# A change to a kernel

A Trainium2 kernel in raw Bass. Each change is traced through the code before it is run; then its result is given, and at the end why.

## The inputs

From the reference program:

~~~python
kernel_name = 'mk_sandwich_d2_jaxref_r8_45d5af'
~~~

The reference program's inputs, by name, type and shape:

~~~text
L0_attn_x: float32 [1, 2048, 256]
L0_attn_W_d_q: float32 [85, 256]
L0_attn_b_d_q: float32 [85]
L0_attn_q_norm_g: float32 [85]
L0_attn_q_norm_b: float32 [85]
L0_attn_W_u_q: float32 [256, 85]
L0_attn_b_u_q: float32 [256]
L0_attn_W_d_kv: float32 [136, 256]
L0_attn_b_d_kv: float32 [136]
L0_attn_kv_norm_g: float32 [128]
L0_attn_kv_norm_b: float32 [128]
L0_attn_W_u_kv: float32 [384, 128]
L0_attn_b_u_kv: float32 [384]
L0_attn_W_o: float32 [256, 256]
L0_attn_b_o: float32 [256]
L0_ffn_w_gate: int8 [256, 1024]
L0_ffn_w_up: int8 [256, 1024]
L0_ffn_w_down: int8 [1024, 256]
L0_ffn_s_gate: float32 [1024]
L0_ffn_s_up: float32 [1024]
L0_ffn_s_down: float32 [256]
L1_attn_w_qkv: float32 [768, 256]
L1_attn_b_qkv: float32 [768]
L1_attn_w_out: float32 [256, 256]
L1_attn_b_out: float32 [256]
L1_ffn_w_gate: int8 [256, 1024]
L1_ffn_w_up: int8 [256, 1024]
L1_ffn_w_down: int8 [1024, 256]
L1_ffn_s_gate: float32 [1024]
L1_ffn_s_up: float32 [1024]
L1_ffn_s_down: float32 [256]
~~~

## The kernel

This version passes the check below. Parts that the changes do not touch are left out, as marked.

~~~python
from contextlib import ExitStack
from collections import namedtuple
import numpy as np
import concourse.bass as bass
from concourse import mybir
ALU = mybir.AluOpType
ACT = mybir.ActivationFunctionType
AX = mybir.AxisListType
F32 = mybir.dt.float32
BF16 = mybir.dt.bfloat16
F16 = mybir.dt.float16
I8 = mybir.dt.int8
P = 128
T = 2048
C = 256
NT = T // P
KC = C // P
H = 16
DH = C // H
DQ = C // 3
DKV = C // 2
DN = DH // 2
DR = DH // 2
INTER = 1024
NI = INTER // P
EPS = 1e-5
CH = 512
NCH = T // CH
TPC = CH // P
HG = 4
NG = H // HG
Q_PARTS = (0, 0, 1, 1, 0, 2)
K_PARTS = (0, 1, 0, 1, 2, 0)
NSTACK = DH * len(Q_PARTS)
NM = 3
KROWS = NSTACK + NM
VW = DH + 1
MASKED = -3.0e38
SCALE = 1.0 / DH ** 0.5
COLS = {"q_g": 0, "q_b": 1, "kv_g": 2, "kv_b": 3, "b_uq": 4, "b_uq_swap": 6, "b_kn": 8, "b_kr": 9,
        "b_qk1": 10, "s_gate": (14, 30), "s_up": (22, 38),
        "cos": 46, "sin": 48}
NCOLS = 50
ROWS = {"b_down": (0, DQ + DKV), "b_v": ((213, 256), (725, 256)), "b_o": ((469, 256), (981, 256)),
        "s_down": ((1237, 256), (1493, 256)), "cos": (1749, 256), "sin": (2005, 256)}
NROWS = 2261
RING = 3
SLOTS = 3
PE_LAT, SEM_NS, DVE_NS, LOAD_NS = 130, 60, 66, 20000
LEAD = 50
Step = namedtuple("Step", "kind n g Q h r c kt off first last hp ring k j sel", defaults=(None,) * 14)
def plan_attention():
# ... lines 53 to 69 left out
    while yt < n_steps:
# ... lines 71 to 90 left out
        _, ready, kind = min(ready_now) if ready_now else min(cand, key=lambda x: (x[1], x[0]))
        pe = max(pe, ready)
        if kind == "S":
# ... lines 94 to 100 left out
            s_done += width // P
            last = si == len(s_units) or s_units[si][0] != n
            order.append(Step("S", n, g, Q, h=h, r=r, c=c, last=last, ring=ring))
            ring += 1
            if last:
# ... lines 106 to 108 left out
        elif kind == "MT":
# ... lines 110 to 112 left out
            ring_free[ring % RING] = dve + SEM_NS
            order.append(Step("MT", mt, g, Q, ring=ring))
            ring += 1
            m_rows[mt] = dve + 2800
            mt += 1
        elif kind == "YT":
# ... lines 119 to 121 left out
            ring_free[ring % RING] = dve + SEM_NS
            order.append(Step("YT", yt, g, Q, ring=ring))
            ring += 1
            yt += 1
        elif kind == "T":
# ... lines 127 to 133 left out
            pair_free[k % 2] = act + SEM_NS
            last = i == len(kts[n]) - 1 and hp == 1
            order.append(Step("T", n, g, Q, kt=kt, off=off, hp=hp, k=k, j=ti // 2, first=diag, last=last))
            k += 1
            if hp == 1:
# ... lines 139 to 146 left out
        else:
# ... lines 148 to 152 left out
            pe += 4 * (CH - off) / 2.4 * 1.08
            last = i == len(kts[n]) - 1
            order.append(Step("PV", n, g, Q, kt=kt, off=off, first=i == 0, last=last, j=pi,
                              sel=sel_used if diag else None))
            if last:
                act = max(act, pe + PE_LAT) + 480
# ... lines 159 to 161 left out
def build_program(nc, D, out):
    STEPS, ORDER = plan_attention()
    NSTEP = len(STEPS)
    RING_N = sum(1 for o in ORDER if o.ring is not None)
    T_N = sum(1 for o in ORDER if o.kind == "T")
    PV_N = sum(1 for o in ORDER if o.kind == "PV")
    SEL_N = max(o.sel for o in ORDER if o.kind == "PV" and o.sel is not None)
    MT_RING = {o.n: o.ring for o in ORDER if o.kind == "MT"}
    YT_RING = {o.n: o.ring for o in ORDER if o.kind == "YT"}
    LAST_T = {o.g: o.k for o in ORDER if o.kind == "T"}
    LAST_PV = {o.g: o.j for o in ORDER if o.kind == "PV"}
    with ExitStack() as ctx:
        def sb(name, shape, dt):
            return ctx.enter_context(nc.sbuf_tensor(name, shape, dt))
        def sem(name):
            return ctx.enter_context(nc.semaphore(name))
        X = sb("X", [P, NT, C], F32)
# ... lines 179 to 181 left out
        region_p = sb("region_p", [P, SLOTS * HG * CH], F32)
        q_stack = sb("q_stack", [P, 2, HG, T], BF16)
        k_stack = sb("k_stack", [P, 2, HG, T], BF16)
        w_attn = sb("w_attn", [P, 2048], F32)
        w_ffn = sb("w_ffn", [P, 3 * KC * INTER], BF16)
# ... lines 187 to 195 left out
        y_chunk = sb("y_chunk", [P, 2, CH], F32)
        m_tile = sb("m_tile", [P, 2, HG * TPC, NCH], F32)
        neg_max = sb("neg_max", [P, 2, HG * TPC], F32)
        m_rem = sb("m_rem", [P, 2, HG * TPC], F32)
# ... lines 200 to 207 left out
        ps = ctx.enter_context(nc.psum_tensor("ps", [P, 8, 512], F32))
        XT = region_a[:].rearrange("p (k t) -> p k t", k=KC)
        Y = region_a[:].rearrange("p (i c) -> p i c", i=NT)
        x16 = region_a[:].bitcast(F16).rearrange("p (s k t) -> p s k t", s=2, k=KC)
        V = region_v[:].rearrange("p (i c) -> p i c", i=NT)
        v_stage = region_vst[:].rearrange("p (b i h w) -> p b i h w", b=2, i=NT, h=HG)
        probs = region_p[:].rearrange("p (s h q) -> p s h q", s=SLOTS, h=HG)
        A = region_p[:, 0:NT * C].rearrange("p (i c) -> p i c", i=NT)
        c_down = region_p[:, 0:NT * (DQ + DKV)].rearrange("p (i c) -> p i c", i=NT)
        q_flat = q_stack[:].rearrange("p b h t -> p (b h t)").bitcast(F32)
        cq_t, ckv_t = (q_flat[:, i * T:(i + 1) * T] for i in (2, 3))
        y_t = q_flat[:, 0:2 * CH].rearrange("p (b k t) -> p b k t", b=2, k=KC * 2)
        gate_r = region_v[:, 0:2 * CH].rearrange("p (s t) -> p s t", s=2)
        fuse_r = region_v[:, 2 * CH:5 * CH].rearrange("p (s t) -> p s t", s=3)
        frem_r = region_v[:, 5 * CH:8 * CH].rearrange("p (s t) -> p s t", s=3)
        flo_r = region_vst[:, 0:3 * CH // 2].bitcast(BF16).rearrange("p (s t) -> p s t", s=3)
        fuse_hi = fuse_r.bitcast(BF16).rearrange("p s (t two) -> p s t two", two=2)[:, :, :, 1]
        frem_hi = frem_r.bitcast(BF16).rearrange("p s (t two) -> p s t two", two=2)[:, :, :, 1]
        w_down = w_attn[:, 0:KC * 213].rearrange("p (k c) -> p k c", k=KC)
        w_kr = w_attn[:, 426:426 + KC * DR].rearrange("p (k c) -> p k c", k=KC)
        w_uq = w_attn[0:DQ, 506:762]
        w_uq_swap = w_attn[0:DQ, 762:1018]
        w_kn = w_attn[:, 1018:1146]
        w_v0 = w_attn[:, 1146:1402]
        w_qkv = w_attn[:, 0:KC * 3 * C].rearrange("p (k c) -> p k c", k=KC)
        w_o = w_attn[:, 1536:2048].rearrange("p (k c) -> p k c", k=KC)
        w_gate, w_up = (w_ffn[:, i * KC * INTER:(i + 1) * KC * INTER].rearrange("p (k c) -> p k c", k=KC)
                        for i in range(2))
        w_dn = w_ffn[:, 2 * KC * INTER:].rearrange("p (k c) -> p k c", k=NI)
        psT = ps[:, 0:4, :].rearrange("p (b h) q -> p b h q", b=2)
        RING0, PV_BANK = 4, 7
        def col(name, width=1, n=P, layer=None, at=0):
            c = COLS[name] if layer is None else COLS[name][layer]
            return cols[0:n, c + at:c + at + width]
        def row(name, layer=None):
            a, n = ROWS[name] if layer is None else ROWS[name][layer]
            return rows[:, a:a + n]
        consts_in = sem("consts_in")
        x_in = [sem(f"x_in{i}") for i in range(4)]
        w_in = [sem(f"w_in{L}") for L in range(2)]
        wraw_in = [sem(f"wraw_in{L}") for L in range(2)]
        wffn_done = [sem(f"wffn_done{L}") for L in range(2)]
        setup_done = sem("setup_done")
        ones_done = sem("ones_done")
        out_stored = sem("out_stored")
        def Sems(stage, *names):
            return namedtuple(stage, names)(*[sem(f"{stage}_{n}") for n in names])
        TURN_IN = ("stats_done", "std_done", "rstd_done", "normed", "added")
        TURN_OUT = ("stats2", "var2", "std2", "rstd2", "xhat", "tpose", "moved_a", "moved_v")
        turn = [Sems(f"turn{k}", *(TURN_IN if k > 0 else ()), *(TURN_OUT if k < 4 else ())) for k in range(5)]
        SPLIT = ("u_ps", "val", "hi", "rem", "mid", "lo", "v_ps", "v_sb")
        proj = [Sems("proj0", *SPLIT, "rot", "down_ps", "down_sb", "stat", "var", "std", "rstd", "z", "zt_ps", "zq_sb",
                     "zkv_sb"), Sems("proj1", *SPLIT)]
        parts_stored = [[sem(f"parts_stored{L}{b}") for b in range(3)] for L in range(2)]
        stack_in = [[sem(f"stack{L}{b}") for b in range(2)] for L in range(2)]
        s = Sems("att", "ring_filled", "ring_free", "negmax", "mparts", "t_filled", "exp_done", "selected",
                 "pv_done", "y_evac", "rcp", "v_staged", "v_ones")
        mrows_in = [sem(f"mrows_in{i}") for i in range(2)]
        MROWS_N = 16 * HG * (NSTEP // 2)
        oproj = [Sems(f"oproj{L}", "yt_ps", "yt_sb", "o_ps", "o_sb", "st") for L in range(2)]
        ffn = [Sems(f"ffn{L}", "gu_ps", "gate", "fuse", "rem", "lo", "down", "evac", "st") for L in range(2)]
        UNITS = [
            [("kr", 0, c) for c in range(NCH)] + [("q", 0, c) for c in range(NCH)]
            + [("kn", 0, c) for c in range(NCH)] + [("q", 1, c) for c in range(NCH)],
            [("qk", m, c) for m in (0, 2, 1, 3) for c in range(NCH)],
        ]
        NU = 16
        VU = NT // 2
        EARLY = (12, 8)
        def v_after(L, u):
            if u < EARLY[L]:
                return range(0)
            n = VU // (NU - EARLY[L])
            return range((u - EARLY[L]) * n, (u - EARLY[L] + 1) * n)
        part_dram = {"q": D["q_parts"], "kn": D["kn_parts"], "kr": D["kr_parts"]}
        def unit_rows(L, u):
            kind, m, c = UNITS[L][u]
            return DR if kind == "kr" else P
        def unit_dram(L, u):
            kind, m, c = UNITS[L][u]
            if kind == "qk":
                t, m = (D["q_parts"], m) if m < 2 else (D["k_parts"], m - 2)
            else:
                t = part_dram[kind]
            n = unit_rows(L, u)
            return t[:, m * P:m * P + n, c * CH:(c + 1) * CH].rearrange("s r t -> r s t")
        block = ctx.enter_context(nc.Block())
        @block.sync
        def _(sp):
            xin = D["x"].rearrange("(i p) c -> p i c", p=P)
            for g in range(4):
                sp.dma_start(X[:, 4 * g:4 * g + 4, :], xin[:, 4 * g:4 * g + 4, :]).then_inc(x_in[g], 16)
            for L in range(2):
                def stack_dmas(g):
                    b = g % 2
                    hs = slice(g * HG * DH, (g + 1) * HG * DH)
                    dmas = []
                    for k, part in enumerate(Q_PARTS):
                        dmas.append((q_stack[DH * k:DH * (k + 1), b, :, :],
                                     D["q_parts"][part, hs, :].rearrange("(h d) t -> d h t", h=HG)))
                    for k, part in enumerate(K_PARTS):
                        if L == 0:
                            src = D["kn_parts"][part, g * HG * DN:(g + 1) * HG * DN, :]
                            dmas.append((k_stack[DH * k:DH * k + DN, b, :, :], src.rearrange("(h d) t -> d h t", h=HG)))
                            if g < 2:
                                dmas.append((k_stack[DH * k + DN:DH * (k + 1), b, :, :],
                                             D["kr_parts"][part, :, :].rearrange("d (o t) -> d o t", o=1)
                                             .broadcast_to([DR, HG, T])))
                        else:
                            dmas.append((k_stack[DH * k:DH * (k + 1), b, :, :],
                                         D["k_parts"][part, hs, :].rearrange("(h d) t -> d h t", h=HG)))
                    return dmas
                def load(b, dma):
                    sp.dma_start(dma[0], dma[1]).then_inc(stack_in[L][b], 16)
                stack0 = stack_dmas(0)
                for u in range(NU):
                    sp.wait_ge(proj[L].lo, u + 1)
                    n = unit_rows(L, u)
                    sp.dma_start(unit_dram(L, u), parts[0:n, u % 3, :, :]).then_inc(parts_stored[L][u % 3], 16)
                    if u == EARLY[L]:
                        for b in range(3):
                            sp.wait_ge(parts_stored[L][b], 16 * ((EARLY[L] - b + 2) // 3))
                    if u >= EARLY[L]:
                        for dma in stack0[:-(-len(stack_dmas(0)) // (NU - EARLY[L]))]:
                            load(0, dma)
                            stack0.remove(dma)
                if L == 0:
                    sp.wait_ge(proj[L].v_ps, VU)
                for dma in stack_dmas(1):
                    load(1, dma)
                for b in range(3):
                    sp.wait_ge(parts_stored[L][b], 16 * ((NU - b + 2) // 3))
                queue = []
                for o in ORDER:
                    if o.kind == "MT":
                        sp.wait_ge(s.ring_free, L * RING_N + o.ring + 1)
                        for h in range(HG):
                            dst = q_stack[NSTACK:KROWS, o.g % 2, h, o.Q * CH:(o.Q + 1) * CH].rearrange(
                                "m (r t) -> m r t", r=TPC)
                            src = m_rows[h * NM * TPC:(h + 1) * NM * TPC, o.n % 2, :]
                            sp.dma_start(dst, src).then_inc(mrows_in[o.n % 2], 16)
                    if o.kind == "T" and o.k == LAST_T[o.g] and o.g + 2 < NG:
                        sp.wait_ge(s.t_filled, L * T_N + o.k + 1)
                        queue = [(o.g % 2, dma) for dma in stack_dmas(o.g + 2)]
                    elif queue and o.kind == "T":
                        load(*queue.pop(0))
            for g in range(4):
                sp.wait_ge(turn[4].added, 4 * g + 4)
                sp.dma_start(out.rearrange("(i p) c -> p i c", p=P)[:, 4 * g:4 * g + 4, :],
                             X[:, 4 * g:4 * g + 4, :]).then_inc(out_stored, 16)
            sp.wait_ge(out_stored, 64)
        @block.gpsimd
        def _(pool):
            def load_weights(L):
                if L == 0:
                    pool.dma_start(w_down, D["w_down"]).then_inc(w_in[0], 16)
                    pool.dma_start(w_kr, D["w_kr"]).then_inc(w_in[0], 16)
                    pool.dma_start(w_uq, D["w_uq"]).then_inc(w_in[0], 16)
                    pool.dma_start(w_uq_swap, D["w_uq_swap"]).then_inc(w_in[0], 16)
                    pool.dma_start(w_kn, D["w_kn"]).then_inc(w_in[0], 16)
                    pool.dma_start(w_v0, D["w_v0"]).then_inc(w_in[0], 16)
                else:
                    pool.wait_ge(oproj[0].o_ps, NT // 2)
                    pool.dma_start(w_qkv, D["w_qkv"]).then_inc(w_in[1], 16)
                pool.dma_start(w_o, D["w_o"][L]).then_inc(w_in[L], 16)
            def load_ffn(L):
                if L == 1:
                    pool.wait_ge(wffn_done[0], 3)
                raw = w_raw[:].bitcast(mybir.dt.int32).rearrange("p (s c) -> p s c", s=3)
                for s, name in enumerate(("w_gate", "w_up", "w_dn")):
                    pool.dma_start(raw[:, s, :], D[name][L]).then_inc(wraw_in[L], 16)
            pool.dma_start(cols[:], D["cols"]).then_inc(consts_in, 16)
            pool.dma_start(rows[:], D["rows"].broadcast_to([P, NROWS])).then_inc(consts_in, 16)
            pool.dma_start(ident[:], D["ident"]).then_inc(consts_in, 16)
            pool.dma_start(ident_bf[:], D["ident_bf"]).then_inc(consts_in, 16)
            pool.dma_start(causal[:], D["causal"]).then_inc(consts_in, 16)
            load_weights(0)
            load_ffn(0)
            nc.gpsimd.memset(k_stack[NSTACK:KROWS, :, :, :], 1.0).then_inc(ones_done, 1)
            pool.wait_ge(ones_done, 1)
            def split_lo(L, u):
                n = unit_rows(L, u)
                pool.wait_ge(proj[L].mid, u + 1)
                nc.gpsimd.tensor_tensor(parts[0:n, u % 3, 2, :], rem[0:n, u % 2, :], parts[0:n, u % 3, 1, :],
                                        ALU.subtract).then_inc(proj[L].lo, 1)
            def add_residual(k, i):
                pool.wait_ge(turn[k].normed, i + 1)
                nc.gpsimd.tensor_tensor(X[:, i, :], X[:, i, :], A[:, i, :], ALU.add).then_inc(turn[k].added, 1)
            def stage_ones(L):
                nc.gpsimd.memset(v_stage[:, :, :, :, DH:VW], 1.0).then_inc(s.v_ones, 1)
            for L in range(2):
                if L == 0:
                    stage_ones(0)
                for u in range(NU):
                    split_lo(L, u)
                pool.wait_ge(proj[L].v_sb, VU)
                if L == 1:
                    stage_ones(1)
                def stage_values(g):
                    nc.gpsimd.tensor_copy(v_stage[:, g % 2, :, :, 0:DH],
                                          V[:, :, g * HG * DH:(g + 1) * HG * DH].rearrange("p i (h d) -> p i h d", h=HG)
                                          ).then_inc(s.v_staged, 1)
                stage_values(0)
                stage_values(1)
                for o in ORDER:
                    if o.kind == "S" and o.last:
                        nm, mr = (m[:, o.n % 2, :].rearrange("p (h r) -> p h r", h=HG) for m in (neg_max, m_rem))
                        mp = m_parts[:, o.n % 2, 0:NM * HG * TPC].rearrange("p (h s r) -> p s h r", s=NM, h=HG)
# ... lines 416 to 425 left out
                        nc.gpsimd.tensor_tensor(mp[:, 2, :, :], mr, mp[:, 1, :, :], ALU.subtract).then_inc(s.mparts, 1)
                    if o.kind == "T" and o.first and o.hp == 1:
                        pool.wait_ge(s.exp_done, L * T_N + o.k + 1)
                        blk = probs[:, o.j % SLOTS, :, o.off:o.off + P]
                        nc.gpsimd.affine_select(out=blk, in_=blk, compare_op=ALU.is_ge, fill=0.0, base=0,
                                                pattern=[[0, HG], [1, P]], channel_multiplier=-1
                                                ).then_inc(s.selected, 1)
                    if o.kind == "PV" and o.j == LAST_PV[o.g] and o.g + 2 < NG:
                        pool.wait_ge(s.pv_done, L * PV_N + o.j + 1)
                        stage_values(o.g + 2)
                if L == 0:
                    load_weights(1)
                for i in range(NT):
                    add_residual(1 + 2 * L, i)
                for u in range(NCH * NI):
                    pool.wait_ge(ffn[L].rem, u + 1)
                    if u >= 3:
# ... lines 443 to 450 left out
        def _(act):
            def turn_scalar(k):
# ... lines 453 to 460 left out
                for u in range(NT // 2):
                    act.wait_ge(tn.tpose, u + 1)
                    src = ps[:, u % 4, :].rearrange("p (k t) -> p k t", k=KC)
                    if k % 2 == 0:
                        nc.scalar.copy(XT[:, :, u * 2 * P:(u + 1) * 2 * P], src).then_inc(tn.moved_a, 1)
                    else:
                        nc.scalar.copy(x16[:, 0, :, u * 2 * P:(u + 1) * 2 * P], src).then_inc(tn.moved_a, 1)
            def convert_ffn(L):
                act.wait_ge(wraw_in[L], 48)
                if L == 1:
                    act.wait_ge(ffn[0].down, NCH * NI)
                n = KC * INTER
                for k in range(3):
                    nc.scalar.copy(w_ffn[:, k * n:(k + 1) * n], w_raw[:, k * n:(k + 1) * n]).then_inc(wffn_done[L], 1)
            def split_hi(L, u):
                n = unit_rows(L, u)
                act.wait_ge(proj[L].val, u + 1)
                if u >= 3:
                    act.wait_ge(parts_stored[L][u % 3], 16 * (u // 3))
                nc.scalar.copy(parts[0:n, u % 3, 0, :], val[0:n, u % 2, :]).then_inc(proj[L].hi, 1)
            def split_mid(L, u):
                n = unit_rows(L, u)
                act.wait_ge(proj[L].rem, u + 1)
                nc.scalar.copy(parts[0:n, u % 3, 1, :], rem[0:n, u % 2, :]).then_inc(proj[L].mid, 1)
            act.wait_ge(setup_done, 3)
            for L in range(2):
                turn_scalar(2 * L)
                convert_ffn(L)
                if L == 0:
                    p = proj[0]
                    act.wait_ge(p.stat, 2 * NT)
                    nc.scalar.activation(std[:], mv[:, :, :, 1], ACT.Sqrt, bias=eps[:]).then_inc(p.std, 1)
                    for g in range(NCH):
                        act.wait_ge(p.zt_ps, g + 1)
                        nc.scalar.activation(cq_t[0:DQ, g * CH:(g + 1) * CH], ps[0:DQ, 4 + 2 * (g % 2), :], ACT.Identity,
                                             scale=col("q_g", n=DQ), bias=col("q_b", n=DQ)).then_inc(p.zq_sb, 1)
                for u in range(NU):
                    split_hi(L, u)
                    if u > 0:
# ... lines 500 to 530 left out
        def _(dve):
            def stats_of(src, i, which, after, done):
                nc.vector.bn_stats(stats[:, i, which, :], src).then_inc(after, 1)
                dve.wait_ge(after, i + 1)
                nc.vector.bn_aggr(mv[:, i, which, :], stats[:, i, which, :]).then_inc(done, 1)
            def turn_vector(k):
                tn = turn[k]
# ... lines 538 to 564 left out
            def unit_value(L, u):
                p = proj[L]
                kind, m, c = UNITS[L][u]
                n = unit_rows(L, u)
                dve.wait_ge(p.u_ps, u + 1)
                if u >= 2:
                    dve.wait_ge(p.rem, u - 1)
                dst = val[0:n, u % 2, :]
                b = 2 * (u % 2)
                bias = {"kr": col("b_kr", n=n), "q": col("b_uq", at=m), "kn": col("b_kn"),
                        "qk": col("b_qk1", at=m)}[kind]
                nc.vector.tensor_scalar(dst, ps[0:n, b, :], bias, None, ALU.add).then_inc(p.val, 1)
            def unit_rem(L, u):
                p = proj[L]
                n = unit_rows(L, u)
                dve.wait_ge(p.hi, u + 1)
                if u >= 2:
                    dve.wait_ge(p.lo, u - 1)
                nc.vector.tensor_tensor(rem[0:n, u % 2, :], val[0:n, u % 2, :], parts[0:n, u % 3, 0, :],
                                        ALU.subtract).then_inc(p.rem, 1)
            def v_value(L, v):
                dve.wait_ge(proj[L].v_ps, v + 1)
                for t in range(2):
                    ins = nc.vector.tensor_tensor(V[:, 2 * v + t, :], ps[:, 6 + v % 2, t * C:(t + 1) * C],
                                                  row("b_v", L), ALU.add)
                ins.then_inc(proj[L].v_sb, 1)
# ... lines 591 to 594 left out
            for L in range(2):
# ... lines 596 to 608 left out
                if L == 0:
                    for i in range(NT):
# ... lines 611 to 615 left out
                        dve.wait_ge(p.down_sb, i + 1)
                        for w, cs in enumerate((slice(0, DQ), slice(DQ, DQ + DKV))):
                            nc.vector.bn_stats(stats[:, i, w, :], c_down[:, i, cs]).then_inc(p.var, 1)
                        dve.wait_ge(p.var, 2 * i + 2)
# ... lines 620 to 624 left out
                    for i in range(NT):
                        for w, cs in enumerate((slice(0, DQ), slice(DQ, DQ + DKV))):
                            nc.vector.tensor_scalar(c_down[:, i, cs], c_down[:, i, cs], mv[:, i, w, 0:1],
                                                    rstd[:, i, w:w + 1], ALU.subtract, ALU.mult).then_inc(p.z, 1)
                    for g in range(NCH):
                        dve.wait_ge(p.zt_ps, g + 1)
                        nc.vector.tensor_scalar(ckv_t[:, g * CH:(g + 1) * CH], ps[:, 5 + 2 * (g % 2), :], col("kv_g"),
                                                col("kv_b"), ALU.mult, ALU.add).then_inc(p.zkv_sb, 1)
                for u in range(NU):
                    unit_value(L, u)
                    if u > 0:
                        unit_rem(L, u - 1)
                    for v in v_after(L, u):
                        v_value(L, v)
                unit_rem(L, NU - 1)
                base = L * RING_N
                for o in ORDER:
                    if o.kind == "S":
                        n = CH if o.c < o.Q else P * (o.r + 1)
                        if o.h == o.r == o.c == 0 and o.n >= 2:
                            dve.wait_ge(s.negmax, L * NSTEP + o.n - 1)
                        dve.wait_ge(s.ring_filled, base + o.ring + 1)
# ... lines 647 to 654 left out
                    if o.kind == "MT":
                        dve.wait_ge(s.ring_filled, base + o.ring + 1)
                        if o.n >= 2:
                            dve.wait_ge(mrows_in[o.n % 2], L * MROWS_N + 16 * HG * (o.n // 2))
                        src = ps[0:NM * HG * TPC, RING0 + o.ring % RING, 0:P // 2].bitcast(BF16)
                        nc.vector.tensor_copy(m_rows[:, o.n % 2, :], src).then_inc(s.ring_free, 1)
                    if o.kind == "YT":
                        dve.wait_ge(s.ring_filled, base + o.ring + 1)
                        y4 = ps[:, RING0 + o.ring % RING, :].rearrange("p (r h w) -> p r h w", r=TPC, h=HG)
                        if o.n >= 1:
                            dve.wait_ge(s.ring_free, base + YT_RING[o.n - 1] + 1)
                        nc.vector.reciprocal(recip[:], y4[:, :, :, DH]).then_inc(s.rcp, 1)
                        dve.wait_ge(s.rcp, L * NSTEP + o.n + 1)
                        dst = Y[:, TPC * o.Q:TPC * (o.Q + 1), o.g * HG * DH:(o.g + 1) * HG * DH]
                        nc.vector.tensor_tensor(dst.rearrange("p r (h d) -> p r h d", h=HG), y4[:, :, :, 0:DH],
                                                recip[:].rearrange("p r (h o) -> p r h o", o=1)
                                                .broadcast_to([P, TPC, HG, DH]), ALU.mult).then_inc(s.ring_free, 1)
                q = oproj[L]
                for u in range(NT // 2):
# ... lines 674 to 682 left out
                def down_out(c):
                    dve.wait_ge(f.down, NI * (c + 1))
                    for t in range(TPC):
                        i = TPC * c + t
                        nc.vector.tensor_tensor(A[:, i, :], ps[:, 4 + t, 0:C], row("s_down", L),
                                                ALU.mult).then_inc(f.evac, 1)
                    for t in range(TPC):
                        i = TPC * c + t
                        dve.wait_ge(f.evac, i + 1)
                        stats_of(A[:, i, :], i, 0, f.st, turn[2 + 2 * L].stats_done)
                for u in range(NCH * NI):
                    c, i = divmod(u, NI)
                    dve.wait_ge(f.gate, u + 1)
# ... lines 696 to 700 left out
                    nc.vector.tensor_tensor(frem_r[:, u % 3, :], fuse_r[:, u % 3, :], fuse_hi[:, u % 3, :],
                                            ALU.subtract).then_inc(f.rem, 1)
                    if i == 2 and c > 0:
                        down_out(c - 1)
                down_out(NCH - 1)
            turn_vector(4)
        @block.tensor
        def _(pe):
            def turn_tensor(k):
                tn = turn[k]
                for u in range(NT // 2):
# ... lines 712 to 722 left out
                    ins.then_inc(tn.tpose, 1)
            def mm(o, a, b, first, last):
                return pe.matmul(o, a, b, start=first, stop=last)
            def unit_products(L, u):
                p = proj[L]
                kind, m, c = UNITS[L][u]
                b = 2 * (u % 2)
                cs = slice(c * CH, (c + 1) * CH)
                if u >= 2:
                    pe.wait_ge(p.val, u - 1)
                if kind == "kr":
                    for kc in range(KC):
                        ins = mm(ps[0:DR, b, :], w_kr[:, kc, :], XT[:, kc, cs], kc == 0, kc == KC - 1)
                elif kind == "q":
                    pe.wait_ge(p.zq_sb, c + 1)
                    pe.wait_ge(p.rot, 6)
                    ins = mm(ps[:, b, :], w_uq[:, m * P:(m + 1) * P], cq_t[0:DQ, cs], True, True)
                elif kind == "kn":
                    pe.wait_ge(p.zkv_sb, c + 1)
                    ins = mm(ps[:, b, :], w_kn, ckv_t[:, cs], True, True)
                else:
                    for kc in range(KC):
                        ins = mm(ps[:, b, :], w_qkv[:, kc, m * P:(m + 1) * P], XT[:, kc, cs], kc == 0, kc == KC - 1)
                ins.then_inc(p.u_ps, 1)
            def v_products(L, v):
                p = proj[L]
                if L == 0 and v == 0:
                    pe.wait_ge(p.zkv_sb, NCH)
                if v >= 2:
                    pe.wait_ge(p.v_sb, v - 1)
                for t in range(2):
                    ts = slice((2 * v + t) * P, (2 * v + t + 1) * P)
                    o = ps[:, 6 + v % 2, t * C:(t + 1) * C]
                    if L == 0:
                        if v < 2:
                            pe.wait_ge(p.zq_sb, NCH)
                        ins = mm(o, ckv_t[:, ts], w_v0, True, True)
                    else:
                        for kc in range(KC):
                            ins = mm(o, XT[:, kc, ts], w_qkv[:, kc, 2 * C:3 * C], kc == 0, kc == KC - 1)
                ins.then_inc(p.v_ps, 1)
            pe.wait_ge(consts_in, 80)
            pe.wait_ge(setup_done, 3)
            pe.wait_ge(ones_done, 1)
            for L in range(2):
                p = proj[L]
                turn_tensor(2 * L)
                pe.wait_ge(turn[2 * L].moved_a, NT // 2)
                pe.wait_ge(w_in[L], 16 * (7 if L == 0 else 2))
                if L == 0:
                    for i in range(NT):
                        if i >= 2:
                            pe.wait_ge(p.down_sb, i - 1)
                        for kc in range(KC):
                            ins = mm(ps[:, 4 + i % 2, 0:DQ + DKV], XT[:, kc, i * P:(i + 1) * P], w_down[:, kc, :],
                                     kc == 0, kc == KC - 1)
                        ins.then_inc(p.down_ps, 1)
                    unit_products(0, 0)
                    unit_products(0, 1)
                    pe.wait_ge(p.down_sb, NT)
                    for g in range(NCH):
                        if g >= 2:
                            pe.wait_ge(p.zq_sb, g - 1)
                            pe.wait_ge(p.zkv_sb, g - 1)
                        b = 4 + 2 * (g % 2)
                        for t in range(TPC):
                            i = TPC * g + t
                            pe.wait_ge(p.z, 2 * i + 2)
                            pe.transpose(ps[0:DQ, b, t * P:(t + 1) * P], c_down[:, i, 0:DQ], ident[:])
                            ins = pe.transpose(ps[:, b + 1, t * P:(t + 1) * P], c_down[:, i, DQ:DQ + DKV], ident[:])
                        ins.then_inc(p.zt_ps, 1)
                    first = 2
                else:
                    first = 0
                for u in range(first, NU):
                    unit_products(L, u)
                    for v in v_after(L, u):
                        v_products(L, v)
                pe.wait_ge(p.val, NU)
                pe.wait_ge(p.v_sb, VU)
                seen = set()
                stepped = set()
                for o in ORDER:
                    if o.ring is not None and o.ring >= RING:
                        pe.wait_ge(s.ring_free, L * RING_N + o.ring - RING + 1)
                    if o.kind == "S":
                        if o.g not in seen:
                            seen.add(o.g)
                            n_dma = [len(Q_PARTS) + len(K_PARTS) * (2 if L == 0 and g < 2 else 1) for g in (o.g % 2, o.g)]
                            pe.wait_ge(stack_in[L][o.g % 2], 16 * (n_dma[0] if o.g < 2 else sum(n_dma)))
                        n = CH if o.c < o.Q else P * (o.r + 1)
                        bank = ps[:, RING0 + o.ring % RING, :]
                        ins = mm(bank[:, 0:n], q_stack[0:NSTACK, o.g % 2, o.h, o.Q * CH + o.r * P:o.Q * CH + (o.r + 1) * P],
                                 k_stack[0:NSTACK, o.g % 2, o.h, o.c * CH:o.c * CH + n], True, o.c < o.Q)
                        if o.c == o.Q:
                            ins = mm(bank[:, n - P:n], ident_bf[:], causal[:], False, True)
                        ins.then_inc(s.ring_filled, 1)
                    if o.kind == "MT":
                        pe.wait_ge(s.mparts, 4 * (L * NSTEP + o.n + 1))
                        pe.transpose(ps[:, RING0 + o.ring % RING, 0:P // 2].bitcast(BF16),
                                     m_parts[:, o.n % 2, :], ident_bf[:]).then_inc(s.ring_filled, 1)
                    if o.kind == "T":
                        if o.n not in stepped:
                            stepped.add(o.n)
                            pe.wait_ge(mrows_in[o.n % 2], L * MROWS_N + 16 * HG * (o.n // 2 + 1))
                        if o.k >= 2:
                            pe.wait_ge(s.exp_done, L * T_N + o.k - 1)
                        for h in range(2):
                            hh = 2 * o.hp + h
                            ins = mm(psT[:, o.k % 2, h, o.off:CH],
                                     k_stack[0:KROWS, o.g % 2, hh, o.kt * P:(o.kt + 1) * P],
                                     q_stack[0:KROWS, o.g % 2, hh, o.Q * CH + o.off:(o.Q + 1) * CH], True, True)
                        ins.then_inc(s.t_filled, 1)
                    if o.kind == "PV":
                        if o.sel is not None:
                            pe.wait_ge(s.selected, L * SEL_N + o.sel)
                        else:
                            pe.wait_ge(s.exp_done, L * T_N + 2 * o.j + 2)
                        if o.first:
                            pe.wait_ge(s.v_staged, L * NG + o.g + 1)
                            if o.n == 0:
                                pe.wait_ge(s.v_ones, L + 1)
                            if o.n > 0:
                                pe.wait_ge(s.y_evac, L * NSTEP + o.n)
                        for h in range(HG):
                            ins = mm(ps[32 * h:32 * h + VW, PV_BANK, o.off:CH], v_stage[:, o.g % 2, o.kt, h, :],
                                     probs[:, o.j % SLOTS, h, o.off:CH], o.first, o.last)
                        ins.then_inc(s.pv_done, 1)
                    if o.kind == "YT":
# ... lines 852 to 859 left out
                def o_transpose(u):
                    if u >= 2:
                        pe.wait_ge(q.yt_sb, u - 1)
                    for t in range(2):
                        for kc in range(KC):
                            ins = pe.transpose(ps[:, u % 2, (2 * t + kc) * P:(2 * t + kc + 1) * P],
                                               Y[:, 2 * u + t, kc * P:(kc + 1) * P], ident[:])
                    ins.then_inc(q.yt_ps, 1)
# ... lines 868 to 883 left out
                def down(u):
                    c, i = divmod(u, NI)
                    pe.wait_ge(f.lo, u + 1)
                    if i == 0 and c > 0:
                        pe.wait_ge(f.evac, TPC * c)
                    for t in range(TPC):
                        for k, part in enumerate((fuse_hi, frem_hi, flo_r)):
                            ins = mm(ps[:, 4 + t, 0:C], part[:, u % 3, t * P:(t + 1) * P], w_dn[:, i, :],
                                     i == 0 and k == 0, i == NI - 1 and k == 2)
                    ins.then_inc(f.down, 1)
                for u in range(NCH * NI):
                    c, i = divmod(u, NI)
                    if u >= 2:
                        pe.wait_ge(f.fuse, u - 1)
                    for w, bank in ((w_gate, u % 2), (w_up, 2 + u % 2)):
                        for kc in range(KC):
                            for k in range(2):
                                ins = mm(ps[:, bank, :], w[:, kc, i * P:(i + 1) * P],
                                         x16[:, k, kc, c * CH:(c + 1) * CH], kc == 0 and k == 0,
                                         kc == KC - 1 and k == 1)
                    ins.then_inc(f.gu_ps, 1)
                    if u >= 2:
                        down(u - 2)
                down(NCH * NI - 2)
                down(NCH * NI - 1)
def kernel(**inputs):
    import concourse.bacc as bacc
    from concourse.bass_utils import run_bass_kernel_spmd
    w = {k: np.asarray(v) for k, v in inputs.items()}
    swap = np.arange(C).reshape(H, DH).copy()
    swap[:, DN:] = np.roll(swap[:, DN:], DR // 2, axis=1)
    swap = swap.reshape(-1)
    inv_freq = (np.float32(1.0 / 10000.0) ** (np.arange(0, DR, 2, dtype=np.float32) / np.float32(DR))).astype(np.float32)
    freqs = np.arange(H, dtype=np.float32)[:, None] * inv_freq[None, :]
    cos, sin = np.cos(freqs).astype(np.float32), np.sin(freqs).astype(np.float32)
    cos_row = np.concatenate([np.ones((H, DN), np.float32), cos, cos], axis=1).reshape(-1)
    sin_row = np.concatenate([np.zeros((H, DN), np.float32), sin, -sin], axis=1).reshape(-1)
    def tiles(a):
        return np.ascontiguousarray(a.reshape(-1, P, a.shape[1]).transpose(1, 0, 2))
    u_kv = w["L0_attn_W_u_kv"].reshape(H, DN + DH, DKV)
    b_ukv = w["L0_attn_b_u_kv"].reshape(H, DN + DH)
    cols = np.zeros((P, NCOLS), np.float32)
    cols[:DQ, 0], cols[:DQ, 1] = w["L0_attn_q_norm_g"], w["L0_attn_q_norm_b"]
    cols[:, 2], cols[:, 3] = w["L0_attn_kv_norm_g"], w["L0_attn_kv_norm_b"]
    cols[:, 4:6] = w["L0_attn_b_u_q"].reshape(2, P).T
    cols[:, 6:8] = w["L0_attn_b_u_q"][swap].reshape(2, P).T
    cols[:, 8] = b_ukv[:, :DN].reshape(-1)
    cols[0:DR, 9] = w["L0_attn_b_d_kv"][DKV:]
    cols[:, 46:48], cols[:, 48:50] = cos_row.reshape(2, P).T, sin_row.reshape(2, P).T
    cols[:, 10:14] = w["L1_attn_b_qkv"][:2 * C].reshape(4, P).T
    for L in range(2):
        cols[:, COLS["s_gate"][L]:COLS["s_gate"][L] + NI] = w[f"L{L}_ffn_s_gate"].reshape(NI, P).T
        cols[:, COLS["s_up"][L]:COLS["s_up"][L] + NI] = w[f"L{L}_ffn_s_up"].reshape(NI, P).T
    rows = np.concatenate([w["L0_attn_b_d_q"], w["L0_attn_b_d_kv"][:DKV], b_ukv[:, DN:].reshape(-1), w["L0_attn_b_o"],
                           w["L1_attn_b_qkv"][2 * C:], w["L1_attn_b_out"], w["L0_ffn_s_down"],
                           w["L1_ffn_s_down"], cos_row, sin_row]).reshape(1, NROWS)
    bf = mybir.dt.np(BF16)
    arrays = {
# ... lines 942 to 948 left out
        "w_uq_swap": np.ascontiguousarray(w["L0_attn_W_u_q"][swap].T),
        "w_kn": np.ascontiguousarray(u_kv[:, :DN].reshape(H * DN, DKV).T),
        "w_v0": np.ascontiguousarray(u_kv[:, DN:].reshape(H * DH, DKV).T),
        "w_qkv": tiles(w["L1_attn_w_qkv"].T),
        "w_o": np.stack([tiles(w["L0_attn_W_o"].T), tiles(w["L1_attn_w_out"].T)]),
# ... lines 954 to 957 left out
    D = {k: nc.dram_tensor(f"in_{k}", v.shape, mybir.dt.from_np(v.dtype), kind="ExternalInput").ap()
         for k, v in arrays.items()}
    for name, n in (("q_parts", C), ("k_parts", C), ("kn_parts", H * DN), ("kr_parts", DR)):
        D[name] = nc.dram_tensor(name, (3, n, T), BF16, kind="Internal").ap()
    out = nc.dram_tensor("out_dram", (T, C), F32, kind="ExternalOutput").ap()
# ... lines 963 to 966 left out
~~~

## The check

Each version is built for the chip and then run in the instruction-level simulator with its race detector on. The run must end, and the outputs must be finite and agree with the reference within bounds. A version can fail by a data race, a semaphore race, a deadlock, NaN or inf, wrong values, a read of memory that it has not written, or a refusal by the build. The simulator fills memory that was never written with NaN and refuses most reads of bytes that still belong to an earlier tile.

## Change 1, to the kernel above

~~~diff
--- before.py
+++ after.py
@@ -260,6 +260,7 @@
                      "zkv_sb"), Sems("proj1", *SPLIT)]
         parts_stored = [[sem(f"parts_stored{L}{b}") for b in range(3)] for L in range(2)]
         stack_in = [[sem(f"stack{L}{b}") for b in range(2)] for L in range(2)]
+        stack_half = [sem(f"stack_half{L}") for L in range(2)]
         s = Sems("att", "ring_filled", "ring_free", "negmax", "mparts", "t_filled", "exp_done", "selected",
                  "pv_done", "y_evac", "rcp", "v_staged", "v_ones")
         mrows_in = [sem(f"mrows_in{i}") for i in range(2)]
@@ -267,9 +268,8 @@
         oproj = [Sems(f"oproj{L}", "yt_ps", "yt_sb", "o_ps", "o_sb", "st") for L in range(2)]
         ffn = [Sems(f"ffn{L}", "gu_ps", "gate", "fuse", "rem", "lo", "down", "evac", "st") for L in range(2)]
         UNITS = [
-            [("kr", 0, c) for c in range(NCH)] + [("q", 0, c) for c in range(NCH)]
-            + [("kn", 0, c) for c in range(NCH)] + [("q", 1, c) for c in range(NCH)],
-            [("qk", m, c) for m in (0, 2, 1, 3) for c in range(NCH)],
+            [(kind, 0, c) for c in range(NCH) for kind in ("kr", "q", "kn")] + [("q", 1, c) for c in range(NCH)],
+            [("qk", m, c) for c in range(NCH) for m in (0, 2)] + [("qk", m, c) for c in range(NCH) for m in (1, 3)],
         ]
         NU = 16
         VU = NT // 2
@@ -298,39 +298,46 @@
             for g in range(4):
                 sp.dma_start(X[:, 4 * g:4 * g + 4, :], xin[:, 4 * g:4 * g + 4, :]).then_inc(x_in[g], 16)
             for L in range(2):
-                def stack_dmas(g):
+                def stack_dmas(g, ts=slice(0, T)):
                     b = g % 2
                     hs = slice(g * HG * DH, (g + 1) * HG * DH)
                     dmas = []
                     for k, part in enumerate(Q_PARTS):
-                        dmas.append((q_stack[DH * k:DH * (k + 1), b, :, :],
-                                     D["q_parts"][part, hs, :].rearrange("(h d) t -> d h t", h=HG)))
+                        dmas.append((q_stack[DH * k:DH * (k + 1), b, :, ts],
+                                     D["q_parts"][part, hs, ts].rearrange("(h d) t -> d h t", h=HG)))
                     for k, part in enumerate(K_PARTS):
                         if L == 0:
-                            src = D["kn_parts"][part, g * HG * DN:(g + 1) * HG * DN, :]
-                            dmas.append((k_stack[DH * k:DH * k + DN, b, :, :], src.rearrange("(h d) t -> d h t", h=HG)))
+                            src = D["kn_parts"][part, g * HG * DN:(g + 1) * HG * DN, ts]
+                            dmas.append((k_stack[DH * k:DH * k + DN, b, :, ts], src.rearrange("(h d) t -> d h t", h=HG)))
                             if g < 2:
-                                dmas.append((k_stack[DH * k + DN:DH * (k + 1), b, :, :],
-                                             D["kr_parts"][part, :, :].rearrange("d (o t) -> d o t", o=1)
-                                             .broadcast_to([DR, HG, T])))
+                                dmas.append((k_stack[DH * k + DN:DH * (k + 1), b, :, ts],
+                                             D["kr_parts"][part, :, ts].rearrange("d (o t) -> d o t", o=1)
+                                             .broadcast_to([DR, HG, ts.stop - ts.start])))
                         else:
-                            dmas.append((k_stack[DH * k:DH * (k + 1), b, :, :],
-                                         D["k_parts"][part, hs, :].rearrange("(h d) t -> d h t", h=HG)))
+                            dmas.append((k_stack[DH * k:DH * (k + 1), b, :, ts],
+                                         D["k_parts"][part, hs, ts].rearrange("(h d) t -> d h t", h=HG)))
                     return dmas
-                def load(b, dma):
-                    sp.dma_start(dma[0], dma[1]).then_inc(stack_in[L][b], 16)
-                stack0 = stack_dmas(0)
+                def load(b, dma, done=None):
+                    sp.dma_start(dma[0], dma[1]).then_inc(done or stack_in[L][b], 16)
+                stored = [0, 0, 0]
+                ready = []
                 for u in range(NU):
                     sp.wait_ge(proj[L].lo, u + 1)
                     n = unit_rows(L, u)
                     sp.dma_start(unit_dram(L, u), parts[0:n, u % 3, :, :]).then_inc(parts_stored[L][u % 3], 16)
-                    if u == EARLY[L]:
+                    stored[u % 3] += 16
+                    if u + 1 in (EARLY[L] // 2 + 1, EARLY[L] + 1):
                         for b in range(3):
-                            sp.wait_ge(parts_stored[L][b], 16 * ((EARLY[L] - b + 2) // 3))
-                    if u >= EARLY[L]:
-                        for dma in stack0[:-(-len(stack_dmas(0)) // (NU - EARLY[L]))]:
-                            load(0, dma)
-                            stack0.remove(dma)
+                            sp.wait_ge(parts_stored[L][b], stored[b] - (16 if b == u % 3 else 0))
+                        half = 0 if u < EARLY[L] else 1
+                        dmas = stack_dmas(0, slice(half * T // 2, (half + 1) * T // 2))
+                        ready += [(dma, half) for dma in dmas]
+                        pace = -(-len(ready) // (EARLY[L] // 2 if half == 0 else NU - EARLY[L]))
+                    for dma, half in ready[:pace] if ready else []:
+                        load(0, dma, stack_half[L] if half == 0 else None)
+                    del ready[:pace if ready else 0]
+                for dma, half in ready:
+                    load(0, dma, stack_half[L] if half == 0 else None)
                 if L == 0:
                     sp.wait_ge(proj[L].v_ps, VU)
                 for dma in stack_dmas(1):
@@ -778,7 +785,6 @@
                                      kc == 0, kc == KC - 1)
                         ins.then_inc(p.down_ps, 1)
                     unit_products(0, 0)
-                    unit_products(0, 1)
                     pe.wait_ge(p.down_sb, NT)
                     for g in range(NCH):
                         if g >= 2:
@@ -791,7 +797,7 @@
                             pe.transpose(ps[0:DQ, b, t * P:(t + 1) * P], c_down[:, i, 0:DQ], ident[:])
                             ins = pe.transpose(ps[:, b + 1, t * P:(t + 1) * P], c_down[:, i, DQ:DQ + DKV], ident[:])
                         ins.then_inc(p.zt_ps, 1)
-                    first = 2
+                    first = 1
                 else:
                     first = 0
                 for u in range(first, NU):
@@ -801,12 +807,14 @@
                 pe.wait_ge(p.val, NU)
                 pe.wait_ge(p.v_sb, VU)
                 seen = set()
+                n_half = 16 * (len(Q_PARTS) + len(K_PARTS) * (2 if L == 0 else 1))
+                pe.wait_ge(stack_half[L], n_half)
                 stepped = set()
                 for o in ORDER:
                     if o.ring is not None and o.ring >= RING:
                         pe.wait_ge(s.ring_free, L * RING_N + o.ring - RING + 1)
                     if o.kind == "S":
-                        if o.g not in seen:
+                        if o.g not in seen and (o.g > 0 or o.Q >= NCH // 2):
                             seen.add(o.g)
                             n_dma = [len(Q_PARTS) + len(K_PARTS) * (2 if L == 0 and g < 2 else 1) for g in (o.g % 2, o.g)]
                             pe.wait_ge(stack_in[L][o.g % 2], 16 * (n_dma[0] if o.g < 2 else sum(n_dma)))
~~~

### Trace

Step 1. Hunks in diff order.
- New semaphores `stack_half[0..1]`.
- `UNITS` is reordered. L=0 runs kr,q,kn per chunk for u=0..11, then q half 1. L=1 runs m=0,2 per chunk for u=0..7, then m=1,3.
- `stack_dmas` gains a column slice `ts`, and `load` gains `done`. SP loads group 0 in two halves, using `stored`, `ready` and `pace`. This touches `q_stack`/`k_stack` b=0, `parts_stored`, `stack_in[L][0]` and the DRAM parts.
- PE drops the early `unit_products(0, 1)`, and `first = 1`.
- PE waits on `stack_half[L]` for `n_half`. The `stack_in` wait for g=0 moves to the first S with `o.Q >= NCH // 2`.

Step 2. Semaphore total. Singles and short lists before turns give 14, turns 8+39+5=52, proj 27, parts_stored 6, stack_in 4, stack_half 2, att 13, mrows 2, oproj 10, ffn 16. That is 146, below the 256 of a NeuronCore.

Step 3. New unit order on PE, L=0. Unit 1 is now `("q",0,0)`, which needs `pe.wait_ge(p.zq_sb, 1)` and `rot` 6. Would it block the transposes that feed `zq_sb`? The `unit_products(0, 1)` call was removed, so PE runs unit 0 (bank 0), the four transpose groups in banks 4..7, then unit 1 (bank 2). ACT makes `zq_sb` before its unit loop, and DVE makes `zkv_sb` before its own. Neither waits for a unit. The lines that increment `rot` are left out; the printed DVE and Pool unit loops hold no such increment, and PE still demands 6 before any q unit.

Step 4. Operands of late kr units. u=9 is kr for c=3 and reads `XT` and `w_kr` (w_attn columns 426..441). `XT` shares region_a with `Y`, whose printed writes come in the YT steps, after PE's `pe.wait_ge(p.val, NU)`. V is region_v. The rotated weights start at column 506. u=2 (kn) waits `zkv_sb` 1. Bank reuse: u=2 waits val 1, u=15 waits val 14. DVE, ACT, Pool and SP all use `unit_rows(L, u)` and `UNITS[L][u]`, so row counts (8 for kr, else 128) agree on each engine.

Step 5. Are the stores of half 0 complete before its loads? For L=0, `EARLY[0] // 2 + 1` is 7, so the trigger is u=6. There `stored` is [48,32,32], and the waits are 32,32,32: units 0..5, exactly kr,q,kn of c=0,1, columns 0..1023. Could unit 6's in-flight store make up slot 0's 32 while unit 3's is unfinished? The Trainium skill's DMA page warns of two DMAs sharing a semaphore. Here ACT's `split_hi` for u=6 waits `parts_stored[0]` at `16 * (u // 3)` = 32 before hi, and SP issues store 6 only after `lo` 7. Store 3 is therefore complete first, and the question is settled by that line.

Step 6. Second trigger, L=0: u=12, `stored` [80,64,64], waits 64,64,64, covering units 0..11. Slot 0's store 9 was awaited by `split_hi` at 12//3=4, value 64. L=1: the trigger at u=4 has stored [32,32,16], waits 32,16,16, units 0..3 = m 0,2 of c 0,1. Trigger u=8 has stored [48,48,48], waits 48,48,32, units 0..7. Group 0 reads rows 0..63 of q/k and 0..31 of kn, all from m=0 or m=2 units. Concurrent later stores hit columns 1024 up or rows 128 up of the same tensors, so they are disjoint.

Step 7. Pacing and counts. Q_PARTS and K_PARTS have six entries each. L=0: 6+12=18 DMAs per half. At u=6 pace is ceil(18/6)=3, and u=6..11 issues 18. At u=12 pace is ceil(18/4)=5, giving 5,5,5,3. L=1: 12 per half; pace 3 over u=4..7, then ceil(12/8)=2 over u=8..13. Before the first trigger `ready` is empty, so `pace` is not evaluated in either expression. Semaphores: `stack_half` gets 288 / 192, against `n_half` = 16*18 = 288 and 16*12 = 192. `stack_in[L][0]` gets 288 / 192 from half 1, against `n_dma[0]` 18 / 12. For g=2 the sum is 30 / 24, still matching.

Step 8. Do earlier loads overwrite live bytes? In L=0 `cq_t`, `ckv_t` are q_flat floats 4096..8191, which are bf16 elements 8192..16383, that is b=1 entirely. Group 0 writes b=0 only. `stack_dmas(1)` still comes after lo 16 and `v_ps` VU. `y_t` is floats 0..1023 in b=0; in L=1 the loads begin after proj[1].lo 5, downstream of layer 0's output projection and ffn. The `k_stack` ones rows 96..98 are outside the loaded rows 0..95.

Step 9. Attention reads. For g=0, Q=0 or 1, S reads q columns Q*512+r*128.. and k columns up to (Q+1)*512, at most 1024, loaded under `stack_half`. T reads keys up to the diagonal, also within 1024, with rows 96..98 covered by `mrows_in` and `ones_done`. With Q=2, the first S reads columns from 1024 and first waits `stack_in` 288. Does T for Q=2 pass it by? T of a step needs its `mrows_in`, fed by MT after its S through `mparts`, and PE takes its waits in program order. `plan_attention` is partly left out, but any order of Q keeps S ahead of its own T. Half 1's DMA writes columns 1024..2047 while Q<2 reads lower ones: distinct bytes in each head row.

Step 10. Can g=2 increments meet the g=0 wait? SP queues them after `t_filled` of group 0's last T, which PE issues after its g=0 wait. The increments are ordered.

Step 11. Legality. Sliced sides are [16,4,1024], [8,4,1024], and the kr broadcast uses `ts.stop - ts.start` = 1024, shapes equal. A repeating source is allowed. Partitions come from dim 0. For `stack_dmas(g)` the default slice gives the old shape. No cycle appears: within a layer, SP waits only on lo and its own stores before the group 0 loads PE needs.

Step 12. No fault follows from the printed lines. The riskiest new access is the S matmul for g=0, Q<2 beside half 1's in-flight loads; `pe.wait_ge(stack_half[L], n_half)` and the `o.Q >= NCH // 2` condition close it. What remains uncertain is where `rot` is produced. The forecast is that the version passes.

Verdict before the run: it passes the check (chance of passing: 88 in 100).

### Result

The version passed the check.

## Why change 1 passed

A near version deadlocked:

~~~text
DeadlockException: Deadlock detected!
simulate(): machine quiescent with 33 timeline(s) still parked — deadlock:
  core 0 I-1438: parked on SemWait { wait: SyncWait { sync_type: semaphore, id: 182, ant_name: Some("proj0_zt_ps"), wait_mode: sem_ge_imm, wait_value: Some(1), wait_reg: None }, receive_overhead_ns: 8 }
  core 0 I-4161: parked on SemWait { wait: SyncWait { sync_type: semaphore, id: 182, ant_name: Some("proj0_zt_ps"), wait_mode: sem_ge_imm, wait_value: Some(1), wait_reg: None }, receive_overhead_ns: 7 }
[cut]
~~~

From that version to this one:

~~~diff
--- before.py
+++ after.py
@@ -786,5 +786,4 @@
                         ins.then_inc(p.down_ps, 1)
                     unit_products(0, 0)
-                    unit_products(0, 1)
                     pe.wait_ge(p.down_sb, NT)
                     for g in range(NCH):
@@ -799,5 +798,5 @@
                             ins = pe.transpose(ps[:, b + 1, t * P:(t + 1) * P], c_down[:, i, DQ:DQ + DKV], ident[:])
                         ins.then_inc(p.zt_ps, 1)
-                    first = 2
+                    first = 1
                 else:
                     first = 0
~~~

With units interleaved, unit 1 of layer 0 is now `("q", 0, 0)`, whose branch begins `pe.wait_ge(p.zq_sb, c + 1)`, a wait for 1. `zq_sb` rises only after the Scalar engine passes `act.wait_ge(p.zt_ps, g + 1)`, and `zt_ps` is raised by PE's own transposes.

The near version still called `unit_products(0, 1)` ahead of those transposes. PE would then wait for `zq_sb`, while Scalar waits for `zt_ps`. The message shows two instructions parked on `proj0_zt_ps` at 1, likely the first `zt_ps` waits of Scalar and Vector. PE's own park is in the cut part. In the old order unit 1 was `("kr", 0, 1)`, which needs only `XT` and `w_kr`, so the early call was harmless.

Removing the call and setting `first = 1` puts only kr unit 0 ahead of the transposes and unit 1 after all four groups. The deciding rule comes from the code: an engine stream must not wait on a value that depends on its own later instruction.

The split loads hold too. SP's waits cover units 0..5 in layer 0 and 0..3 in layer 1 before half 0 is read back, and `pe.wait_ge(stack_half[L], n_half)` guards Q below 2.

On a chip. No chip run of this version is shown, and a pass in the simulator leaves that open.

The trace in hindsight. The forecast was right. Step 3 decided it: it asked whether unit 1 would block the transposes and closed this with the removed call. Step 2 is false: "att 13" should be 12, so "That is 146" should be 145, still below 256. Steps 5 to 7 recount correctly: stores [48,32,32] at u=6, [80,64,64] at u=12, and 288 and 192 for `stack_half`. Step 3 left the producer of `rot` open because its lines are left out; the pass settles in the simulator that PE's wait for 6 is met. Step 9 rested partly on the left-out `plan_attention`; the pass shows no fault there in the simulator.

To carry over. When a work list is reordered, look at every call that names an entry by fixed index ahead of the loop, and check that the new entry's waits do not depend on later instructions of the same engine.
